# A larger set of groups gathered ahead in the node phase, an earlier interleave of their stores, and a later read of the slot numbers on the vector engine in the edge phase

A Trainium2 kernel in raw Bass, reviewed for correctness before it was run.

## The reference

~~~python
import numpy as np
import jax
import jax.numpy as jnp
def _softmax(x, axis=-1):
    return jax.nn.softmax(x, axis=axis)
def _gelu(x):
    return jax.nn.gelu(x, approximate=True)
def _silu(x):
    return jax.nn.silu(x)
def _sigmoid(x):
    return jax.nn.sigmoid(x)
def _layernorm(x, axis=-1, eps=1e-05):
    m = jnp.mean(x, axis=axis, keepdims=True)
    v = jnp.var(x, axis=axis, keepdims=True)
    return (x - m) / jnp.sqrt(v + eps)
def _scatter_add(tgt, idx, src, axis=0):
    return tgt.at[idx].add(src)
def _segment_sum(src, seg, n):
    return jax.ops.segment_sum(src, seg, n)
kernel_name = 'mk_gps_d1_gnn_r8_c4d255'
def setup_inputs(seed: int=0):
    np.random.seed(seed)
    _w = jnp.asarray
    def _rec_inputs():
        import jax
        import jax.numpy as jnp
        _gk = jax.random.key(seed)
        x = -0.0003713 + 1 * jax.random.normal(jax.random.fold_in(_gk, 1), (6250, 256), jnp.float32)
        _s = jax.random.randint(jax.random.fold_in(_gk, 2), (100000,), 0, 6250, jnp.int32)
        _d = jax.random.randint(jax.random.fold_in(_gk, 3), (100000,), 0, 6250, jnp.int32)
        _loop = jnp.arange(6250, dtype=jnp.int32)
        src = jnp.concatenate([_s, _d, _loop])
        dst = jnp.concatenate([_d, _s, _loop])
        _o = jnp.argsort(dst, stable=True)
        src = src[_o]
        dst = dst[_o]
        edge_attr_16 = -0.00010739 + 0.99994 * jax.random.normal(jax.random.fold_in(_gk, 12), (206250, 16), jnp.float32)
        edge_attr_4 = jax.random.uniform(jax.random.fold_in(_gk, 13), (206250, 4), jnp.float32, 0.0, 1)
        return (x, src, dst, edge_attr_16, edge_attr_4)
    x, src, dst, edge_attr_16, edge_attr_4 = _rec_inputs()
    def _L0_gnn_setup():
        import jax, jax.numpy as jnp
        import numpy as np
        N = 6250
        E = 100000
        IN_DIM = 256
        H = 8
        D = 32
        T = 4
        F = 16
        NEG_SLOPE = 0.2
        key = jax.random.key(seed)
        ks = jax.random.split(key, 9)
        feat = jax.random.normal(ks[0], (N, IN_DIM), dtype=jnp.float32)
        e_pro = jax.random.normal(ks[1], (E, F), dtype=jnp.float32)
        mask = jax.random.uniform(ks[2], (E, T), dtype=jnp.float32)
        W_n = jax.random.normal(ks[3], (IN_DIM, H * D), dtype=jnp.float32) * (1.0 / np.sqrt(IN_DIM))
        attn_l = jax.random.normal(ks[4], (H, D, T), dtype=jnp.float32) * 0.1
        attn_r = jax.random.normal(ks[5], (H, D, T), dtype=jnp.float32) * 0.1
        attn_m = jax.random.normal(ks[6], (H, F, T), dtype=jnp.float32) * 0.1
        src = jax.random.randint(ks[7], (E,), 0, N, dtype=jnp.int32)
        dst = jax.random.randint(ks[8], (E,), 0, N, dtype=jnp.int32)
        return {'feat': feat, 'e_pro': e_pro, 'mask': mask, 'W_n': W_n, 'attn_l': attn_l, 'attn_r': attn_r, 'attn_m': attn_m, 'src': src, 'dst': dst}
    _L0_gnn_all = _L0_gnn_setup()
    _L0_gnn_in = {k: v for k, v in _L0_gnn_all.items() if k in ('W_n', 'attn_l', 'attn_r', 'attn_m')}
    del _L0_gnn_all
    def _L0_mix_setup():
        import jax, jax.numpy as jnp
        import numpy as np
        HEADS = 8
        DIM_HEAD = 32
        SCALE = DIM_HEAD ** (-0.5)
        EPS = 1e-05
        def _layernorm_gamma(x, gamma):
            mu = jnp.mean(x, axis=-1, keepdims=True)
            var = jnp.var(x, axis=-1, keepdims=True)
            return (x - mu) * jax.lax.rsqrt(var + EPS) * gamma
        key = jax.random.key(seed)
        k1, k2, k3 = jax.random.split(key, 3)
        B, N, D = (8, 2048, 256)
        hidden = HEADS * DIM_HEAD
        x = jax.random.normal(k1, (B, N, D), dtype=jnp.float32)
        Wqkv = jax.random.normal(k2, (D, 3 * hidden), dtype=jnp.float32) * D ** (-0.5)
        Wout = jax.random.normal(k3, (hidden, D), dtype=jnp.float32) * hidden ** (-0.5)
        gamma = jnp.ones((D,), dtype=jnp.float32)
        return {'x': x, 'Wqkv': Wqkv, 'Wout': Wout, 'gamma': gamma}
    _L0_mix_all = _L0_mix_setup()
    _L0_mix_in = {k: v for k, v in _L0_mix_all.items() if k in ('Wqkv', 'Wout', 'gamma')}
    del _L0_mix_all
    def _L0_ffn_setup():
        import jax, jax.numpy as jnp
        import numpy as np
        BN_EPS = 0.001
        def _bn(h, g, b, m, v):
            return g * (h - m) * jax.lax.rsqrt(v + BN_EPS) + b
        key = jax.random.key(seed)
        ks = jax.random.split(key, 8)
        B, F, Df = (256, 64, 256)
        E, H, D = (8, 256, 256)
        s1 = 1.0 / np.sqrt(Df)
        s2 = 1.0 / np.sqrt(H)
        return {'x': jax.random.normal(ks[0], (B, F, Df), jnp.float32), 'Wr': jax.random.normal(ks[1], (Df, E), jnp.float32) * s1, 'br': jnp.zeros((E,), jnp.float32), 'W1': jax.random.normal(ks[2], (E, Df, H), jnp.float32) * s1, 'b1': jnp.zeros((E, H), jnp.float32), 'g1': jnp.ones((E, H), jnp.float32), 'be1': jnp.zeros((E, H), jnp.float32), 'm1': jnp.zeros((E, H), jnp.float32), 'v1': jnp.ones((E, H), jnp.float32), 'W2': jax.random.normal(ks[3], (E, H, H), jnp.float32) * s2, 'b2': jnp.zeros((E, H), jnp.float32), 'g2': jnp.ones((E, H), jnp.float32), 'be2': jnp.zeros((E, H), jnp.float32), 'm2': jnp.zeros((E, H), jnp.float32), 'v2': jnp.ones((E, H), jnp.float32), 'Wo': jax.random.normal(ks[4], (E, H, D), jnp.float32) * s2, 'bo': jnp.zeros((E, D), jnp.float32)}
    _L0_ffn_all = _L0_ffn_setup()
    _L0_ffn_in = {k: v for k, v in _L0_ffn_all.items() if k in ('Wr', 'br', 'W1', 'b1', 'g1', 'be1', 'm1', 'v1', 'W2', 'b2', 'g2', 'be2', 'm2', 'v2', 'Wo', 'bo')}
    del _L0_ffn_all
    return {'x': x, 'src': src, 'dst': dst, 'edge_attr_16': edge_attr_16, 'edge_attr_4': edge_attr_4, 'L0_gnn_W_n': _L0_gnn_in['W_n'], 'L0_gnn_attn_l': _L0_gnn_in['attn_l'], 'L0_gnn_attn_r': _L0_gnn_in['attn_r'], 'L0_gnn_attn_m': _L0_gnn_in['attn_m'], 'L0_mix_Wqkv': _L0_mix_in['Wqkv'], 'L0_mix_Wout': _L0_mix_in['Wout'], 'L0_mix_gamma': _L0_mix_in['gamma'], 'L0_ffn_Wr': _L0_ffn_in['Wr'], 'L0_ffn_br': _L0_ffn_in['br'], 'L0_ffn_W1': _L0_ffn_in['W1'], 'L0_ffn_b1': _L0_ffn_in['b1'], 'L0_ffn_g1': _L0_ffn_in['g1'], 'L0_ffn_be1': _L0_ffn_in['be1'], 'L0_ffn_m1': _L0_ffn_in['m1'], 'L0_ffn_v1': _L0_ffn_in['v1'], 'L0_ffn_W2': _L0_ffn_in['W2'], 'L0_ffn_b2': _L0_ffn_in['b2'], 'L0_ffn_g2': _L0_ffn_in['g2'], 'L0_ffn_be2': _L0_ffn_in['be2'], 'L0_ffn_m2': _L0_ffn_in['m2'], 'L0_ffn_v2': _L0_ffn_in['v2'], 'L0_ffn_Wo': _L0_ffn_in['Wo'], 'L0_ffn_bo': _L0_ffn_in['bo']}
def reference(x, src, dst, edge_attr_16, edge_attr_4, L0_gnn_W_n, L0_gnn_attn_l, L0_gnn_attn_r, L0_gnn_attn_m, L0_mix_Wqkv, L0_mix_Wout, L0_mix_gamma, L0_ffn_Wr, L0_ffn_br, L0_ffn_W1, L0_ffn_b1, L0_ffn_g1, L0_ffn_be1, L0_ffn_m1, L0_ffn_v1, L0_ffn_W2, L0_ffn_b2, L0_ffn_g2, L0_ffn_be2, L0_ffn_m2, L0_ffn_v2, L0_ffn_Wo, L0_ffn_bo):
    import jax
    import jax.numpy as jnp
    def _L0_gnn_ref(feat, e_pro, mask, W_n, attn_l, attn_r, attn_m, src, dst):
        import jax, jax.numpy as jnp
        import numpy as np
        N = 6250
        E = 100000
        IN_DIM = 256
        H = 8
        D = 32
        T = 4
        F = 16
        NEG_SLOPE = 0.2
        feat_src = (feat @ W_n).reshape(N, H, D)
        el = jnp.einsum('nhd,hdt->nht', feat_src, attn_l)
        er = jnp.einsum('nhd,hdt->nht', feat_src, attn_r)
        em = jnp.einsum('ef,hft->eht', e_pro, attn_m)
        left = jnp.einsum('eht,et->eh', el[src], mask)
        right = jnp.einsum('eht,et->eh', er[dst], mask)
        em_e = jnp.einsum('eht,et->eh', em, mask)
        e = (left + right + em_e) / 3.0
        e = jnp.where(e > 0, e, NEG_SLOPE * e)
        e_max = jax.ops.segment_max(e, dst, num_segments=N)
        e_exp = jnp.exp(e - e_max[dst])
        e_sum = jax.ops.segment_sum(e_exp, dst, num_segments=N)
        a = e_exp / e_sum[dst]
        msg = feat_src[src] * a[:, :, None]
        rst = jax.ops.segment_sum(msg, dst, num_segments=N)
        return rst.reshape(N, H * D)
    def _L0_mix_ref(x, Wqkv, Wout, gamma):
        import jax, jax.numpy as jnp
        import numpy as np
        HEADS = 8
        DIM_HEAD = 32
        SCALE = DIM_HEAD ** (-0.5)
        EPS = 1e-05
        def _layernorm_gamma(x, gamma):
            mu = jnp.mean(x, axis=-1, keepdims=True)
            var = jnp.var(x, axis=-1, keepdims=True)
            return (x - mu) * jax.lax.rsqrt(var + EPS) * gamma
        B, N, D = x.shape
        qkv = x @ Wqkv
        q, k, v = jnp.split(qkv, 3, axis=-1)
        def to_heads(t):
            return t.reshape(B, N, HEADS, DIM_HEAD).transpose(0, 2, 1, 3)
        q, k, v = map(to_heads, (q, k, v))
        q = jax.nn.softmax(q, axis=-1) * SCALE
        k = jax.nn.softmax(k, axis=2)
        context = jnp.einsum('bhnd,bhne->bhde', k, v)
        out = jnp.einsum('bhde,bhnd->bhne', context, q)
        out = out.transpose(0, 2, 1, 3).reshape(B, N, HEADS * DIM_HEAD)
        out = out @ Wout
        return _layernorm_gamma(out, gamma)
    def _L0_ffn_ref(x, Wr, br, W1, b1, g1, be1, m1, v1, W2, b2, g2, be2, m2, v2, Wo, bo):
        import jax, jax.numpy as jnp
        import numpy as np
        BN_EPS = 0.001
        def _bn(h, g, b, m, v):
            return g * (h - m) * jax.lax.rsqrt(v + BN_EPS) + b
        feat = jnp.mean(x, axis=0)
        w = jax.nn.softmax(feat @ Wr + br, axis=-1)
        h = jnp.einsum('bfd,edh->bfeh', x, W1) + b1
        h = jax.nn.relu(_bn(h, g1, be1, m1, v1))
        h = jnp.einsum('bfeh,ehk->bfek', h, W2) + b2
        h = jax.nn.relu(_bn(h, g2, be2, m2, v2))
        y = jnp.einsum('bfeh,ehd->bfed', h, Wo) + bo
        return jnp.einsum('bfed,fe->bfd', y, w)
    xn = _layernorm(x, axis=-1)
    x = x + _L0_gnn_ref(xn, edge_attr_16, edge_attr_4, L0_gnn_W_n, L0_gnn_attn_l, L0_gnn_attn_r, L0_gnn_attn_m, src, dst) + _L0_mix_ref(xn[None], L0_mix_Wqkv, L0_mix_Wout, L0_mix_gamma)[0]
    x = x + _L0_ffn_ref(_layernorm(x, axis=-1)[None], L0_ffn_Wr, L0_ffn_br, L0_ffn_W1, L0_ffn_b1, L0_ffn_g1, L0_ffn_be1, L0_ffn_m1, L0_ffn_v1, L0_ffn_W2, L0_ffn_b2, L0_ffn_g2, L0_ffn_be2, L0_ffn_m2, L0_ffn_v2, L0_ffn_Wo, L0_ffn_bo)[0]
    return x
_drawn_inputs = setup_inputs
def setup_inputs(seed=0):
    import zlib
    import numpy as np
    out = dict(_drawn_inputs(seed))
    spreads = {'L0_mix_gamma': (1.0, 0.2),
     'L0_ffn_br': (0.0, 0.341),
     'L0_ffn_b1': (0.0, 0.407),
     'L0_ffn_g1': (1.0, 0.2),
     'L0_ffn_be1': (0.0, 0.422),
     'L0_ffn_m1': (0.0, 0.403),
     'L0_ffn_v1': (1.0, 0.6),
     'L0_ffn_b2': (0.0, 0.287),
     'L0_ffn_g2': (1.0, 0.2),
     'L0_ffn_be2': (0.0, 0.307),
     'L0_ffn_m2': (0.0, 0.296),
     'L0_ffn_v2': (1.0, 0.6),
     'L0_ffn_bo': (0.0, 0.1)}
    factors = {'edge_attr_16': 3.168,
     'edge_attr_4': 2.792,
     'L0_gnn_attn_r': 3.562,
     'L0_gnn_attn_m': 3.044}
    for name, (base, spread) in spreads.items():
        noise = np.random.default_rng([zlib.crc32(name.encode()), seed]).standard_normal(out[name].shape)
        drawn = base * np.exp(spread * noise) if base else spread * noise
        out[name] = jnp.asarray(drawn.astype(out[name].dtype))
    for name, factor in factors.items():
        out[name] = (out[name] * factor).astype(out[name].dtype)
    return out
~~~

## The kernel before

This version passed the check below.

Parts that the change does not touch are left out, as marked.

~~~python
from contextlib import ExitStack
from functools import partial
import concourse.bass as bass
from concourse import mybir
F32 = mybir.dt.float32
BF16 = mybir.dt.bfloat16
I32 = mybir.dt.int32
U16 = mybir.dt.uint16
F32R = mybir.dt.float32r
ALU = mybir.AluOpType
ACT = mybir.ActivationFunctionType
AX_X = mybir.AxisListType.X
RMAX = bass.bass_isa.ReduceOp.max
P = 128
N = 6250
NT = -(-N // P)
NP = NT * P
LAST = N - (NT - 1) * P
D = 256
KD = D // P
H = 8
DH = D // H
T = 4
HT = H * T
F = 16
E = 206250
C = 8
GE = C * P
G = -(-E // GE)
EP = G * GE
PAD_DST = 8191
V = G + NT - 1
VK = -(-V // P)
VP = VK * P
ROW = D + HT
HW = DH + 1
SUMS = H * HW + H
K = V // 2
SLOTS = 4
GSLOTS = 7
NEAR = 8
PRE = 30
EARLY = 16
AHEAD = [0, 1] + [8 + i * (G - 8) // (PRE - 2) for i in range(PRE - 2)]
XB = 4
XC = 7
BEFORE = 3
NEG = -1.0e30
SLOPE = 0.2
THIRD = 1.0 / 3.0
FIRST = 6
LEAD = 5
LN_EPS = 1e-5
BN_EPS = 1e-3
SCALE = DH ** -0.5
X = 8
EL = EP // P
class Kit:
    def __init__(self, nc, ctx):
        self.nc, self.ctx = nc, ctx
    def sb(self, name, shape, dt=F32):
        return self.ctx.enter_context(self.nc.sbuf_tensor(name, shape, dt))
    def ps(self, name, shape, dt=F32):
        return self.ctx.enter_context(self.nc.psum_tensor(name, shape, dt))
    def sem(self, name):
        return self.ctx.enter_context(self.nc.semaphore(name))
def row_of(t, n=1):
    return bass.ds(t, n)
def settle(eng):
    eng.nop(nofuse=True)
def later(t):
    return not (isinstance(t, int) and t < 2)
def tiles(eng, *stages, between=None, unrolled=False, at=(), start=None):
    def step(t, s):
        for body, lag in stages:
            if isinstance(t, int) and not 0 <= t - lag < NT:
                continue
            body(t - lag, (s + lag) % 2)
    for t in range(5):
        step(t, t % 2)
        if start and t == 0:
            start()
    if between:
        between()
    if unrolled:
        for t in range(5, NT):
            step(t, t % 2)
            if t in at:
                at[t]()
    else:
        with eng.Fori(0, (NT - 5) // 2) as k:
            for u in (0, 1):
                step(k * 2 + (5 + u), (5 + u) % 2)
    for t in range(NT, NT + max(lag for _, lag in stages)):
        step(t, t % 2)
class Constants:
    def __init__(self, nc, ctx):
        kit = Kit(nc, ctx)
        self.ident = kit.sb("ident", [P, P])
        self.identb = kit.sb("identb", [P, P], BF16)
        self.pcol_i = kit.sb("pcol_i", [P, 1], I32)
        self.bdm = kit.sb("bdm", [C * F, C * HT])
def phase_nodes(nc, io, scr, kept_on):
    with ExitStack() as ctx:
        kit = Kit(nc, ctx)
        sb, ps, sem = kit.sb, kit.ps, kit.sem
        with ExitStack() as early:
            d_em, dn_em, d_lin, dp_lin = (
                early.enter_context(nc.sbuf_tensor(n, [P, EL], I32)) for n in ("d_em", "dn_em", "d_lin", "dp_lin"))
            dm = early.enter_context(nc.sbuf_tensor("dm", [P, EL], F32))
            d16 = early.enter_context(nc.sbuf_tensor("d16", [P, EL], U16))
            pen = early.enter_context(nc.sbuf_tensor("pen", [P, EL], BF16))
            gcol, gcol_t, gcol_n = (early.enter_context(nc.sbuf_tensor(n, [P, 2], I32)) for n in ("gcol", "gcol_t", "gcol_n"))
            gcol_b = early.enter_context(nc.sbuf_tensor("gcol_b", [P, 2], F32))
            grow, grow_n = (early.enter_context(nc.sbuf_tensor(n, [1, G - 1], I32)) for n in ("grow", "grow_n"))
            vrow = early.enter_context(nc.sbuf_tensor("vrow", [P, VP], I32))
            vrow_f = early.enter_context(nc.sbuf_tensor("vrow_f", [P, VP], F32))
            passed = early.enter_context(nc.sbuf_tensor("passed", [P, 2, VP], BF16))
            ones = early.enter_context(nc.sbuf_tensor("ones", [P, P], BF16))
            group_i, tile_i, quot, slot, upto = (
                early.enter_context(nc.sbuf_tensor(n, [1, VP], I32)) for n in ("group_i", "tile_i", "quot", "slot", "upto"))
            tile_f = early.enter_context(nc.sbuf_tensor("tile_f", [1, VP], F32))
        with ExitStack() as early:
            er3 = early.enter_context(nc.sbuf_tensor("er3", [P, NT, 3 * HT], BF16))
        ktile = sb("ktile", [P, NT, D])
        with ExitStack() as early:
            trow = early.enter_context(nc.sbuf_tensor("trow", [P, XB, ROW], F32))
            wcat = early.enter_context(nc.sbuf_tensor("wcat", [P, KD, D + 2 * HT], F32))
            wnT = early.enter_context(nc.sbuf_tensor("wnT", [P, KD, D], F32))
            bd = early.enter_context(nc.sbuf_tensor("bd", [P, KD, 2 * HT], F32))
            xin = early.enter_context(nc.sbuf_tensor("xin", [P, XB, D], F32))
# ... lines 132 to 155 left out
        qrs = sb("qrs", [P, NT, H])
        pidx = sb("pidx", [P, PRE * C], I32)
        cen = sb("cen", [P, P])
        rstd_x = sb("rstd_x", [P, NT])
# ... lines 160 to 213 left out
        derived = sem("e_derived")
        passed_ok = sem("e_passed_ok")
        counted = sem("e_counted")
        visits_ok = sem("e_visits_ok")
        stored = sem("e_stored")
        STORED = 10 + C
        ZEROED, UNIT, READY = 2, 11, 13
        REST = G - 1 - P
        block = ctx.enter_context(nc.Block())
        def flat(t, at):
            return t[:, row_of(at), :].rearrange("p a n -> p (a n)")
        @block.sync
        def _(sp):
            def load_x(t):
                if t >= XB:
                    sp.wait_ge(stats, t - XB + 1)
                sp.dma_start(xin[:, t % XB, :], io["x"][t]).then_inc(x_in[t % XB], 16)
            def load_xT(c):
                if c >= 2:
                    sp.wait_ge(xT_in[c % 2], 16 * (c // 2))
                sp.dma_start(xq[:, c * XC:(c + 1) * XC, :], io["xT"][:, c * XC:(c + 1) * XC, :]).then_inc(xT_in[c % 2], 16)
            def load_xs(first, last):
                for t in range(first, last):
                    load_x(t)
                    if t % XC == XB and t // XC + 2 < NT // XC:
                        load_xT(t // XC + 2)
            sp.dma_start(wnT[:, :, :], io["W_nT"].rearrange("(c p) n -> p c n", p=P)).then_inc(weights_in, 16)
            sp.dma_start(wcat[:, :, 0:D], io["W_n"].rearrange("(c p) n -> p c n", p=P)).then_inc(weights_in, 16)
            sp.wait_ge(made, ZEROED)
            for h in range(H):
                rows = slice(DH * (h % 4), DH * (h % 4) + DH)
                sp.dma_start(bd[rows, h // 4, T * h:T * h + T], io["attn_l"][h]).then_inc(weights_in, 16)
            load_x(0)
            load_xT(0)
            for t in range(1, XB):
                load_x(t)
            load_xT(1)
            late = [
                (wqkv[:, :, :], io["Wqkv"].rearrange("(c p) n -> p c n", p=P)),
                (wout[:, :, :], io["Wout"].rearrange("(c p) n -> p c n", p=P)),
                (gamma[:, :], io["gamma"].rearrange("(a n) -> a n", a=1).broadcast_to([P, D])),
            ]
            for dst, name in ((d_em, "dst_em"), (dn_em, "dst_next_em"), (d_lin, "dst_lin"), (dp_lin, "dst_prev_lin")):
                sp.dma_start(dst[:, :], io[name].rearrange("(p n) -> p n", p=P)).then_inc(dst_in, 16)
            first = io["group_first"]
            sp.dma_start(gcol[:, 0:1], first[0:P].rearrange("(p a) -> p a", a=1)).then_inc(dst_in, 16)
            sp.dma_start(gcol[0:REST, 1:2], first[P:G - 1].rearrange("(p a) -> p a", a=1)).then_inc(dst_in, 16)
            sp.dma_start(grow[:, :], first.rearrange("(a n) -> a n", a=1)).then_inc(dst_in, 16)
            load_xs(XB, NT // 2)
            for dst, src in late:
                sp.dma_start(dst, src).then_inc(late_in, 16)
            sp.dma_start(pidx[:, :], io["src_ahead"]).then_inc(late_in, 16)
            for c in range(C):
                sp.dma_start(bdm[F * c:F * c + F, HT * c:HT * c + HT].rearrange("f (h t) -> f h t", h=H),
                             io["attn_m"].rearrange("h f t -> f h t")).then_inc(stored, 16)
            sp.wait_ge(derived, 1)
            sp.dma_start(scr["dm"].rearrange("g p c -> (g p c)").rearrange("(q n) -> q n", q=P),
                         dm[:, :]).then_inc(stored, 16)
            sp.wait_ge(derived, 2)
            sp.dma_start(scr["dst16"].rearrange("(p n) -> p n", p=P), d16[:, :]).then_inc(stored, 16)
            sp.wait_ge(derived, 3)
            sp.dma_start(scr["pen"][0:EP].rearrange("(p n) -> p n", p=P), pen[:, :]).then_inc(stored, 16)
            sp.dma_start(scr["pen"][EP:EP + 1].rearrange("(p n) -> p n", p=1), pen[0:1, 0:1]).then_inc(stored, 16)
            load_xs(NT // 2, 3 * NT // 4)
            sp.wait_ge(visits_ok, 1)
            for name, row in (("visit_group", group_i), ("visit_tile", tile_i), ("visit_tile_f", tile_f),
                              ("visit_slot", slot), ("visit_ready", upto), ("group_visit", grow)):
                sp.dma_start(scr[name].rearrange("(a n) -> a n", a=1), row[:, :]).then_inc(stored, 16)
            load_xs(3 * NT // 4, NT)
            def store_ahead(i):
                sp.wait_ge(staged[i % 2], 16 * C * (i // 2 + 1))
                sp.dma_start(scr["ahead"][i], stage[:, i % 2, :, :].rearrange("p c n -> p (c n)")) \
                    .then_inc(ahead_out[i % 2], 16)
            for i in range(EARLY):
                store_ahead(i)
            sp.wait_ge(er_step, 5)
            sp.dma_start(scr["er"], er3[:, :, :]).then_inc(stored, 16)
            sp.wait_ge(kmaxb_ok, 1)
            def reload(t, s):
                if t >= XB:
                    sp.wait_ge(mixf_ok, t - XB + 1)
                sp.dma_start(xre[:, t % XB, :], io["x"][t]).then_inc(x_in[t % XB], 16)
            def store_mix(t, s):
                sp.wait_ge(mixf_ok, t + 1)
                sp.dma_start(scr["xmix"][t], mixf[:, t % XB, :]).then_inc(mix_out[t % XB], 16)
            turns = dict(zip(range(6, NT, 4), range(EARLY, PRE)))
            tiles(sp, (reload, 0), (store_mix, 3), unrolled=True, at={t: partial(store_ahead, i) for t, i in turns.items()})
            for i in range(EARLY + len(turns), PRE):
                store_ahead(i)
            for i in range(2):
                sp.wait_ge(ahead_out[i], 16 * len(range(i, PRE, 2)))
            sp.wait_ge(stored, 16 * (STORED + 1))
            for i in range(XB):
                sp.wait_ge(mix_out[i], 16 * len(range(i, NT, XB)))
        @block.gpsimd
        def _(pool):
            pool.memset(bd[:, :, :], 0.0).then_inc(made, 1)
            pool.memset(bdm[:, :], 0.0).then_inc(made, 1)
            pool.memset(ident[:, :], 0.0).then_inc(made, 1)
            pool.memset(cen[:, :], 1.0 / D).then_inc(made, 1)
            pool.memset(eps[:, :], LN_EPS).then_inc(made, 1)
            pool.memset(vtile[:, :, D:D + 1], 1.0).then_inc(made, 1)
            pool.iota(grow_n[:, :], pattern=[[1, G - 1]], base=1, channel_multiplier=0).then_inc(made, 1)
            pool.iota(gcol_n[:, :], pattern=[[P, 2]], base=1, channel_multiplier=1).then_inc(made, 1)
            pool.iota(vrow[:, :], pattern=[[1, VP]], base=0, channel_multiplier=0).then_inc(made, 1)
            pool.memset(ones[:, :], 1.0).then_inc(made, 1)
            pool.iota(pcol_i[:, :], pattern=[[0, 1]], base=0, channel_multiplier=1).then_inc(made, 1)
            pool.wait_ge(made, UNIT)
            pool.affine_select(out=ident[:, :], in_=ident[:, :], compare_op=ALU.not_equal, fill=1.0,
                               base=0, pattern=[[-1, P]], channel_multiplier=1).then_inc(made, 1)
            pool.affine_select(out=vtile[:, NT - 1, D:D + 1], in_=vtile[:, NT - 1, D:D + 1], compare_op=ALU.is_ge,
                               fill=0.0, base=LAST - 1, pattern=[[0, 1]],
                               channel_multiplier=-1).then_inc(made, 1)
            pool.wait_ge(made, READY)
            pool.tensor_copy(identb[:, :], ident[:, :]).then_inc(made, 1)
            def store_table(t, s):
                pool.wait_ge(trow_ok, t * 2 + 1)
                pool.dma_start(scr["table"][t], trow[:, t % XB, :]).then_inc(table_out[t % XB], 16)
            tiles(pool, (store_table, 0), unrolled=True)
            pool.wait_ge(late_in, 16 * 4)
            for i in range(XB):
                pool.wait_ge(table_out[i], 16 * len(range(i, NT, XB)))
            def gather_ahead(i):
                if i >= 2:
                    pool.wait_ge(ahead_out[i % 2], 16 * (i // 2))
                for c in range(C):
                    pool.indirect_dma_start(
                        out=stage[:, i % 2, c, :], out_offset=None, in_=scr["table_rows"],
                        in_offset=bass.IndirectOffsetOnAxis(ap=pidx[:, i * C + c:i * C + c + 1], axis=0),
                    ).then_inc(staged[i % 2], 16)
            for i in range(PRE):
                gather_ahead(i)
        @block.scalar
        def _(act):
            act.wait_ge(made, ZEROED)
            for h in range(H):
                rows = slice(DH * (h % 4), DH * (h % 4) + DH)
                act.dma_start(bd[rows, h // 4, HT + T * h:HT + T * h + T], io["attn_r"][h]).then_inc(weights_in, 16)
            act.wait_ge(attn_w, 1)
            for k in range(KD):
                act.copy(wcat[:, k, D:D + 2 * HT], ps_ft[k][:, 0:2 * HT]).then_inc(attn_wc, 1)
            act.wait_ge(made, UNIT)
            def spread(t, s):
                act.wait_ge(var_ok, t + 1)
                act.activation(rstd_x[:, t:t + 1], mv[:, s, 1:2], ACT.Sqrt, bias=eps[:, 0:1]).then_inc(std, 1)
            def keep_row(t, s):
                act.wait_ge(proj, t + 1)
                act.wait_ge(rstd_ok, t + 1)
                if t >= XB:
                    act.wait_ge(table_out[t % XB], 16 * (t // XB))
                act.mul(trow[:, t % XB, :], ps_ft[s][:, 0:ROW], rstd_x[:, t:t + 1]).then_inc(trow_ok, 1)
                act.mul(er_f[:, t, :], ps_ft[s][:, ROW:ROW + HT], rstd_x[:, t:t + 1]).then_inc(trow_ok, 1)
            tiles(act, (spread, 0), (keep_row, 2), unrolled=True)
            act.wait_ge(stored, 16 * STORED)
            act.wait_ge(made, READY)
            def keep(t, s):
                act.wait_ge(qkv, t + 1)
                settle(act)
                act.mul(flat(ktile, t), ps_qk[s][:, D:2 * D], rstd_x[:, row_of(t)]).then_inc(kept, 1)
                act.mul(flat(xq, t), ps_qk[s][:, 0:D], rstd_x[:, row_of(t)]).then_inc(kept, 1)
                act.mul(vtile[:, row_of(t), 0:D].rearrange("p a n -> p (a n)"), ps_v[s][:, 0:D],
                        rstd_x[:, row_of(t)]).then_inc(kept, 1)
            def exp_q(t, s):
                act.wait_ge(qsub, t + 1)
                settle(act)
                act.activation(flat(xq, t), flat(xq, t), ACT.Exp).then_inc(qexp, 1)
            tiles(act, (keep, 0), (exp_q, 1))
            def exp_k(t, s):
                act.wait_ge(ksub, t + 1)
                act.activation(kexp[:, t % XB, :], kexp[:, t % XB, :], ACT.Exp).then_inc(kexp_ok, 1)
            tiles(act, (exp_k, 0), unrolled=True)
# ... lines 385 to 394 left out
        def _(dve):
# ... lines 396 to 454 left out
            tiles(dve, (measure, 0), (norm, 1), unrolled=True,
                  at={5: edge_tables, 20: visit_rows, 38: center_late}, start=center_weights)
            def heads(t):
                return xq[:, row_of(t), :].rearrange("p a (h d) -> p (a h) d", h=H)
# ... lines 459 to 548 left out
        def _(pe):
# ... lines 550 to 560 left out
            pe.wait_ge(centered, KD)
            def part(t, at, k):
                return t[:, row_of(at), k * P:k * P + P].rearrange("p a n -> p (a n)")
            def project(t, s):
                pe.wait_ge(xT_in[t // XC % 2], 16 * (t // XC // 2 + 1))
# ... lines 566 to 576 left out
            def mean_late():
# ... lines 578 to 584 left out
                last.then_inc(mean_ps, 1)
            tiles(pe, (project, 0), unrolled=True, at={14: count_visits, 36: mean_late})
            pe.wait_ge(centered, 3 * KD)
            def project_qkv(t, s):
# ... lines 589 to 640 left out
def phase_edges(nc, io, scr, kept_on):
    with ExitStack() as ctx:
# ... lines 643 to 715 left out
        LOADS = 12
        block = ctx.enter_context(nc.Block())
        def known(k, low):
            return isinstance(k, int) and k < low
        def pairs(eng, step, after):
# ... lines 721 to 731 left out
        def _(sp):
# ... lines 733 to 751 left out
            def loads(k, s):
                at = [(of_visit(vg, k * 2 + j, G - 1), of_visit(vt, k * 2 + j, NT - 1)) for j in range(2)]
                if not (isinstance(k, int) and k < SLOTS):
                    sp.wait_ge(mend_ok, k - (SLOTS - 1))
                    sp.wait_ge(z_mm, k - (SLOTS - 1))
                    settle(sp)
                for j in range(2):
                    load(*at[j], s, j)
            def store(w, q, j):
                t = of_visit(vt, w * 2 + j, NT - 1)
                sp.wait_ge(acc_ok, w * 2 + (j + 1))
                settle(sp)
                if j == 1:
                    sp.wait_ge(acc_out[2 * q], (w - q) * 8 + 16)
                elif not known(w, 1):
                    sp.wait_ge(acc_out[2 * (1 - q) + 1], w * 8 + q * 8)
                settle(sp)
# ... lines 769 to 772 left out
            def step(k, s):
                if not known(k, 3):
                    store(k - 3, (s + 1) % 2, 1)
                if not (isinstance(k, int) and k + SLOTS >= K):
                    loads(k + SLOTS, s)
                if not (known(k, 2) or isinstance(k, int) and k >= K + 2):
                    store(k - 2, s % 2, 0)
            pairs(sp, step, 3)
# ... lines 781 to 817 left out
        def _(act):
            def heads(t, col):
                return t[:, col:col + HW]
            def one_hot(k, s, j):
                act.wait_ge(oh_ps, k * 2 + (j + 1))
                if not known(k, SLOTS):
                    act.wait_ge(sums, k * 2 - (2 * SLOTS - 2))
                act.copy(oh[:, s, j, :, :], ps_o[:, 0:C, :]).then_inc(oh_ok, 1)
            def take_sums(w, j):
                act.wait_ge(dd_ok, w * 3 + (j + 2))
                act.activation(sc[:, j, :, :], dd[:, j, :, :], ACT.Exp, scale=THIRD).then_inc(sc_ok, 1)
                act.wait_ge(sc_ok, w * 2 + (j + 1))
                if not known(w, 1):
                    act.wait_ge(acc_ok, w * 2 - (1 - j))
                for h in range(H):
                    cols = slice(h * HW, h * HW + HW)
                    act.mul(tmp[:, j, cols], ps_s[j][:, cols], sc[:, j, 1, h:h + 1]).then_inc(tmp_ok, 1)
            def rescale(w, q, j):
                new, old = 2 * q + j, (2 * q + j + 3) % 4
                if j == 1 or not known(w, 1):
                    act.wait_ge(acc_ok, w * 2 + j)
                for h in range(H):
# ... lines 840 to 851 left out
            def step(k, s):
                merging = not known(k, 2)
                more = not (isinstance(k, int) and k + 1 >= K)
                if merging:
# ... lines 856 to 869 left out
        def _(dve):
# ... lines 871 to 881 left out
            def select(k, s):
                q = s % 2
                dve.wait_ge(in_[s], loaded(k, s))
                if not known(k, 2):
                    dve.wait_ge(oh_ps, k * 2 - 2)
                for j in range(2):
                    dve.tensor_scalar(ohT[:, q, j, :], d16r[:, s, j, :], nodeid[:, row_of(k * 2 + j)], None,
                                      ALU.is_equal).then_inc(ohT_ok, 1)
            def logits(k, s):
                q2 = 2 * C
                dve.wait_ge(z_mm, k + 1)
                dve.tensor_tensor(
                    zm[:, :].rearrange("p (c h t) -> p c h t", c=q2, h=H),
                    ps_z[:, :].rearrange("p (c h t) -> p c h t", c=q2, h=H),
                    a4[:, s, :, :].rearrange("p j (c t) -> p (j c) t", t=T).unsqueeze(2).broadcast_to([P, q2, H, T]),
                    ALU.mult).then_inc(zm_ok, 1)
            def over_terms(k):
                dve.wait_ge(zm_ok, k + 1)
                dve.tensor_reduce(lg[:, :], zm[:, :].rearrange("p (n t) -> p n t", t=T), AX_X, ALU.add).then_inc(lg_ok, 1)
            def leak(k):
                dve.wait_ge(lg_ok, k + 1)
                for j in range(2):
                    one = lg[:, j * C * H:(j + 1) * C * H].rearrange("p (c h) -> p c h", h=H)
                    dve.scalar_tensor_tensor(e[:, :].rearrange("p (c j h) -> p c j h", j=2, h=H)[:, :, j, :], one, SLOPE,
                                             one, ALU.mult, ALU.max).then_inc(e_ok, 1)
            def absent(w):
                dve.wait_ge(sums, w * 2 + 2)
                dve.tensor_scalar(absn[:, :, :], ps_s2[:, :, 0:H * HW].rearrange("p j (h w) -> p j h w", w=HW)[:, :, :, DH],
                                  0.5, NEG, ALU.is_lt, ALU.mult).then_inc(small, 1)
            def group_maxima(w):
                dve.wait_ge(small, w * 2 + 1)
                dve.tensor_tensor(gmax[:, :, :], ps_s2[:, :, H * HW:SUMS], absn[:, :, :], ALU.add).then_inc(small, 1)
            def maxima_of(b):
                return acc[:, b, H * HW:SUMS]
            def new_maximum(w, q, j):
                if not known(w, 2):
                    dve.wait_ge(acc_out[2 * q + j], (w - q) * 8)
                dve.scalar_tensor_tensor(maxima_of(2 * q + j), maxima_of((2 * q + j + 3) % 4), fresh[:, row_of(w * 2 + j)],
                                         gmax[:, j, :], ALU.add, ALU.max).then_inc(max_ok, 1)
            def old_below(w, q, j):
                dve.scalar_tensor_tensor(dd[:, j, 0, :], maxima_of((2 * q + j + 3) % 4), fresh[:, row_of(w * 2 + j)],
                                         maxima_of(2 * q + j), ALU.add, ALU.subtract).then_inc(dd_ok, 1)
            def group_below(q):
                dve.tensor_tensor(dd[:, :, 1, :], gmax[:, :, :], acc[:, 2 * q:2 * q + 2, H * HW:SUMS],
                                  ALU.subtract).then_inc(dd_ok, 1)
            def join(w, q, j):
                dve.wait_ge(tmp_ok, w * (2 * H) + (j + 1) * H)
                dve.wait_ge(scaled, w * (2 * H) + (j + 1) * H)
                dve.tensor_tensor(acc[:, 2 * q + j, 0:H * HW], acc[:, 2 * q + j, 0:H * HW], tmp[:, j, :],
                                  ALU.add).then_inc(acc_ok, 1)
            def slot_of(k, j):
                return dve.value_load(vslot[0:1, row_of(k * 2 + j)], min_val=0, max_val=GSLOTS - 1)
            def messages(k, s, j, at):
                b = 2 * (s % 2) + j
                dve.wait_ge(p_ok, k * 2 + 1)
                m4 = msg[:, b, :, 0:H * HW].rearrange("p c (h w) -> p c h w", w=HW)
                dve.tensor_tensor(m4[:, :, :, 0:DH],
                                  gat[:, row_of(at), :, 0:D].rearrange("p a c (h d) -> p (a c) h d", h=H),
                                  ps_p.rearrange("p (c j h) -> p c j h", j=2, h=H)[:, :, j, :].unsqueeze(3)
                                  .broadcast_to([P, C, H, DH]),
                                  ALU.mult).then_inc(msg_ok, 1)
            def scans(k, s):
                dve.wait_ge(eT_ps, k + 1)
                dve.tensor_tensor_scan(ps_e[0:2 * H, 0:GE], penr[:, s, 0:GE], ps_e[0:2 * H, 0:GE], NEG,
                                       ALU.add, ALU.max).then_inc(runf_ok, 1)
                if not known(k, 1):
                    dve.wait_ge(m_ps, k)
                dve.wait_ge(runf_ok, k + 1)
                dve.tensor_tensor_scan(runm[:, ::-1], penr[:, s, GE:0:-1], ps_e[0:2 * H, GE - 1::-1], NEG,
                                       ALU.add, ALU.max).then_inc(runm_ok, 1)
            def differences(k, s):
                q = s % 2
                dve.wait_ge(m_ps, k + 1)
                dve.tensor_tensor(dlt[:, q, :], e[:, :], ps_m[:, 0:2 * C * H], ALU.subtract).then_inc(dlt_ok, 1)
                dve.tensor_tensor(msg[:, 2 * q:2 * q + 2, :, H * HW:SUMS],
                                  ps_m[:, 0:2 * C * H].rearrange("p (c j h) -> p j c h", j=2, h=H),
                                  dme[:, s, :, :].unsqueeze(3).broadcast_to([P, 2, C, H]),
                                  ALU.mult).then_inc(mend_ok, 1)
            select(0, 0)
            select(1, 1)
            logits(0, 0)
            def step(k, s):
                alive = not (isinstance(k, int) and k >= K)
                merging = not (known(k, 2) or isinstance(k, int) and k >= K + 2)
                w, q = k - 2, s % 2
                if not known(k, 1) and not (isinstance(k, int) and k > K):
                    at = [slot_of(k - 1, j) for j in range(2)]
                if alive:
                    over_terms(k)
                if not known(k, 3):
                    join(k - 3, 1 - q, 1)
                if alive:
                    leak(k)
                if merging:
                    absent(w)
                    group_maxima(w)
                    dve.wait_ge(small, w * 2 + 2)
                    new_maximum(w, q, 0)
                    dve.wait_ge(max_ok, w * 2 + 1)
                    new_maximum(w, q, 1)
                    old_below(w, q, 0)
                    dve.wait_ge(max_ok, w * 2 + 2)
                    group_below(q)
                    old_below(w, q, 1)
                if not known(k, 1) and not (isinstance(k, int) and k > K):
                    messages(k - 1, (s - 1) % SLOTS, 0, at[0])
                    messages(k - 1, (s - 1) % SLOTS, 1, at[1])
                if alive:
                    scans(k, s)
                if alive:
                    dve.wait_ge(runm_ok, k + 1)
                if merging:
                    join(w, q, 0)
                if not (isinstance(k, int) and k + 2 >= K):
                    select(k + 2, (s + 2) % SLOTS)
                if not (isinstance(k, int) and k + 1 >= K):
                    logits(k + 1, (s + 1) % SLOTS)
                if alive:
                    differences(k, s)
            pairs(dve, step, 3)
        @block.tensor
        def _(pe):
            pe.wait_ge(tables_in, 16 * 5)
            def turn_one_hot(k, s, j):
                if j == 1 or not known(k, 1):
                    pe.wait_ge(oh_ok, k * 2 + j)
                settle(pe)
                for c in range(C):
                    last = pe.transpose(ps_o[:, c, :], ohT[:, s % 2, j, c * P:(c + 1) * P], identb[:, :])
                last.then_inc(oh_ps, 1)
            def edge_terms(k, s):
                if not known(k, 1):
                    pe.wait_ge(zm_ok, k)
                for j in range(2):
                    pe.matmul(ps_z[:, j * C * HT:(j + 1) * C * HT], a16[:, s, j, :], bdm[:, :], start=(j == 0), stop=False,
                              skip_group_check=True)
                for j in range(2):
                    for c in range(C):
                        for part in range(3):
                            pe.matmul(ps_z[:, (j * C + c) * HT:(j * C + c + 1) * HT],
                                      ohT[:, s % 2, j, c * P:(c + 1) * P],
                                      er3[:, s, j, part * HT:(part + 1) * HT], start=False,
                                      stop=False, skip_group_check=True)
            def slots_of(k):
                at = [pe.value_load(vslot[0:1, row_of(k * 2 + j)], min_val=0, max_val=GSLOTS - 1) for j in range(2)]
                return at, pe.value_load(vready[0:1, row_of(k * 2 + 1)], min_val=1, max_val=G)
            def source_terms(at, groups):
                pe.wait_ge(ready, groups)
                for j in range(2):
                    last = pe.matmul(ps_z[:, j * C * HT:(j + 1) * C * HT].rearrange("p (c n) -> p c n", c=C), ident[:, :],
                                     gat[:, row_of(at[j]), :, D:ROW].rearrange("p a c n -> p (a c) n"),
                                     start=False, stop=True, skip_group_check=True)
                last.then_inc(z_mm, 1)
            def turn_logits(k, s):
                pe.wait_ge(e_ok, k * 2 + 2)
                if not known(k, 1):
                    pe.wait_ge(runm_ok, k)
                for c in range(C):
                    last = pe.transpose(ps_e[0:2 * H, c * P:(c + 1) * P], e[:, c * 2 * H:(c + 1) * 2 * H], ident[:, :])
                last.then_inc(eT_ps, 1)
            def turn_maxima(k, s):
                pe.wait_ge(runm_ok, k + 1)
                if not known(k, 1):
                    pe.wait_ge(mend_ok, k)
                    pe.wait_ge(msg_ok, k * 2)
                settle(pe)
                for c in range(C):
                    last = pe.transpose(ps_m[:, c * 2 * H:(c + 1) * 2 * H], runm[0:2 * H, c * P:(c + 1) * P],
                                        ident[0:2 * H, 0:2 * H])
                last.then_inc(m_ps, 1)
            def segment_sums(k, s, j, chunks):
                if chunks[0] == 0:
                    pe.wait_ge(msg_ok, k * 2 + (j + 1))
                    pe.wait_ge(p_ok, k * 2 + 2)
                    pe.wait_ge(mend_ok, k + 1)
                    pe.wait_ge(oh_ok, k * 2 + (j + 1))
                    if not known(k, 1):
                        pe.wait_ge(tmp_ok, k * (2 * H) - (1 - j) * H)
                for c in chunks:
# ... lines 1061 to 1070 left out
            def step(k, s):
                alive = not (isinstance(k, int) and k >= K)
                more = not (isinstance(k, int) and k + 1 >= K)
                summing = not known(k, 1) and not (isinstance(k, int) and k > K)
                s1, s0 = (s + 1) % SLOTS, (s - 1) % SLOTS
                if alive:
# ... lines 1077 to 1084 left out
                if more:
                    at, groups = slots_of(k + 1)
                    turn_one_hot(k + 1, s1, 1)
                if summing:
                    segment_sums(k - 1, s0, 1, range(0, BEFORE))
                if more:
                    source_terms(at, groups)
                if alive:
                    turn_maxima(k, s)
# ... lines 1094 to 1096 left out
def phase_ffn(nc, io, scr, kept_on):
    B = 4
    NB = -(-NT // B)
    with ExitStack() as ctx:
# ... lines 1101 to 1185 left out
        ORDER = [(0, 0), (0, 1), (1, 0), (0, 2), (1, 1), (1, 2)] + [(x, i) for x in range(2, X) for i in range(3)]
        PARTS = {part: n + 1 for n, part in enumerate(ORDER)}
        def halves(n):
            return -(-n // 2)
        FULL = NT // B
# ... lines 1191 to 1511 left out
INPUTS = {
    "x": ((NT, P, D), F32), "xT": ((P, NT, D), F32), "W_n": ((D, D), F32), "W_nT": ((D, D), F32),
    "attn_l": ((H, DH, T), F32), "attn_r": ((H, DH, T), F32), "attn_m": ((H, F, T), F32),
    "Wqkv": ((D, 3 * D), F32), "Wout": ((D, D), F32), "gamma": ((D,), F32),
    "src": ((P, G * C), I32), "src_ahead": ((P, PRE * C), I32), "a4": ((G, P, C * T), F32), "a16": ((G, C * F, P), F32),
    "dst_em": ((EP,), I32), "dst_next_em": ((EP,), I32), "dst_lin": ((EP,), I32),
    "dst_prev_lin": ((EP,), I32), "group_first": ((G - 1,), I32),
# ... lines 1519 to 1521 left out
SCRATCH = {
# ... lines 1523 to 1525 left out
    "visit_slot": ((VP,), I32), "visit_ready": ((VP,), I32), "group_visit": ((G - 1,), I32),
    "acc": ((NT, P, SUMS), F32), "ahead": ((PRE, P, C * ROW), F32),
}
def build(nc):
    io = {n: nc.dram_tensor(f"in_{n}", s, dt, kind="ExternalInput").ap() for n, (s, dt) in INPUTS.items()}
    io["out"] = nc.dram_tensor("out", (N, D), F32, kind="ExternalOutput").ap()
    scr = {n: nc.dram_tensor(f"scratch_{n}", s, dt).ap() for n, (s, dt) in SCRATCH.items()}
# ... lines 1533 to 1538 left out
def lay_out(i):
# ... lines 1540 to 1558 left out
    laid = {
        "x": xp.reshape(NT, P, D),
        "xT": xp.reshape(NT, P, KD, P).transpose(3, 0, 2, 1).reshape(P, NT, D), "W_nT": np.asarray(i["L0_gnn_W_n"]).T,
        "src": edges(i["src"]).reshape(G * C, P).T,
        "src_ahead": edges(i["src"]).reshape(G, C, P)[AHEAD].reshape(PRE * C, P).T,
        "a4": edges(i["edge_attr_4"]).reshape(G, C, P, T).transpose(0, 2, 1, 3).reshape(G, P, C * T),
        "a16": edges(i["edge_attr_16"]).reshape(G, C, P, F).transpose(0, 1, 3, 2).reshape(G, C * F, P),
# ... lines 1566 to 1583 left out
~~~

## The change

The change raises the number of edge groups whose source rows are gathered during the node phase from 30 to 32, so the edge phase has fewer gathers of its own. Eighteen of the staged groups are now stored before the mix loop. The remaining stores are interleaved with the mix loop every four tiles, starting two tiles sooner. In the edge phase, the vector engine reads its gather slot numbers after the reduction and leaky step instead of at the top of the step, so the register loads do not delay the first vector work.

~~~diff
--- before.py
+++ after.py
@@ -38,10 +38,10 @@
 K = V // 2
 SLOTS = 4
 GSLOTS = 7
 NEAR = 8
-PRE = 30
-EARLY = 16
+PRE = 32
+EARLY = 18
 AHEAD = [0, 1] + [8 + i * (G - 8) // (PRE - 2) for i in range(PRE - 2)]
 XB = 4
 XC = 7
 BEFORE = 3
@@ -295,9 +295,9 @@
                 sp.dma_start(xre[:, t % XB, :], io["x"][t]).then_inc(x_in[t % XB], 16)
             def store_mix(t, s):
                 sp.wait_ge(mixf_ok, t + 1)
                 sp.dma_start(scr["xmix"][t], mixf[:, t % XB, :]).then_inc(mix_out[t % XB], 16)
-            turns = dict(zip(range(6, NT, 4), range(EARLY, PRE)))
+            turns = dict(zip(range(4, NT, 4), range(EARLY, PRE)))
             tiles(sp, (reload, 0), (store_mix, 3), unrolled=True, at={t: partial(store_ahead, i) for t, i in turns.items()})
             for i in range(EARLY + len(turns), PRE):
                 store_ahead(i)
             for i in range(2):
@@ -963,16 +963,16 @@
             def step(k, s):
                 alive = not (isinstance(k, int) and k >= K)
                 merging = not (known(k, 2) or isinstance(k, int) and k >= K + 2)
                 w, q = k - 2, s % 2
-                if not known(k, 1) and not (isinstance(k, int) and k > K):
-                    at = [slot_of(k - 1, j) for j in range(2)]
                 if alive:
                     over_terms(k)
                 if not known(k, 3):
                     join(k - 3, 1 - q, 1)
                 if alive:
                     leak(k)
+                if not known(k, 1) and not (isinstance(k, int) and k > K):
+                    at = [slot_of(k - 1, j) for j in range(2)]
                 if merging:
                     absent(w)
                     group_maxima(w)
                     dve.wait_ge(small, w * 2 + 2)
~~~

## The check

The check is the build for the chip, then a run in the instruction-level simulator with its race detector on. The run must end, and the outputs must be finite and agree with the reference within bounds. The ways it can end:

A. it passes
B. a data race: two accesses to the same memory (SBUF, PSUM or DRAM) that nothing orders, a PSUM bank conflict among them
C. a semaphore race: a wait that different increments can meet, or an increment or clear that is not ordered with a wait and can change what the wait sees
D. deadlock or hang: instructions wait on each other for ever, whether the build finds the cycle, the simulator stops, or the run times out
E. NaN or inf turns up in an output or on the way
F. wrong values: finite, but they differ from the reference by more than the check allows
G. a read of memory that was never written or still holds another tile's data, or an access out of bounds
H. the build refuses the kernel: no space, an operand or instruction that the hardware rules do not allow, or a check of the builder such as low-precision accumulation
I. the chip stops the program with an error

## The review, before the run

**Constants.** `N = 6250` gives `NT = 49`. `E = 206250` gives `G = 202`, `V = 250` and `K = 125`. The new `AHEAD` ends at `8 + 29*194//30 = 195`, below 202. Its step is about 6.5, so no group repeats. `src_ahead`, `pidx`, `scr["ahead"]` and the layout code all take their sizes from `PRE`. `pidx` grows by 64 bytes per partition. The full SBUF sum cannot be seen, so a refusal for space stays slightly possible.

**Vector engine move.** `at` is still set under the same condition as the two `messages(k - 1, ...)` calls, and before them. The moved `value_load` reads `vslot`, which the step does not write. `over_terms`, `join` and `leak` do not use `at`. No semaphore count changes. Safe.

**Early stores.** `store_ahead(0..17)` now runs before `er_step` and `kmaxb_ok`. Gather `i` needs only `ahead_out[i % 2] >= 16 * (i // 2)`, the table stores and `late_in >= 64`. `late_in` gets exactly four DMAs, issued earlier. ACT's wait for `16 * STORED` is met earlier too: 8 `bdm` + 4 table + 6 visit stores = 18. Nothing circular here.

**Interleaved stores: the place that deserves least trust.** `turns = dict(zip(range(4, NT, 4), range(EARLY, PRE)))` has keys 4, 8, ..., 48. Those twelve keys map to stores 18 to 29. The tail loop starts at `EARLY + len(turns) = 30` and issues 30 and 31. All 14 late stores look covered on paper.

`tiles` consults `at` only in `for t in range(5, NT): step(t, t % 2); if t in at: at[t]()`. The first five tiles come from `for t in range(5): step(t, t % 2)`, which calls only `start` and never looks at `at`. Key 4 is therefore never visited. `store_ahead(18)` is not issued, yet `len(turns)` counts it as done. The old first key was 6, inside the visited range, so the old schedule dropped nothing.

The semaphores on the two stage halves then go as follows.

- Half 0 has received stores 0, 2, ..., 16. That is nine stores, so `ahead_out[0] = 144`.
- Gather 18 needs 144 and runs. Half 0 has then seen ten gathers, so `staged[0] = 10 * 128 = 1280`.
- Gather 19 needs `ahead_out[1] >= 144`, met by stores 1, 3, ..., 17. It runs, and `store_ahead(19)` at tile 8 also passes.
- Gather 20 waits for `ahead_out[0] >= 160`. The tenth store on that half should have been store 18, so the value stays at 144. The pool queue stops there.
- At tile 12, SP enters `store_ahead(20)`, which waits for `staged[0] >= 16 * 8 * 11 = 1408`. The value stays at 1280 because gather 20 is behind the pool's wait.

SP waits for the pool and the pool waits for SP. SP also issues no `reload` past tile 12, so the engines of the mix loop starve and the block cannot end. The closing wait `ahead_out[0] >= 256` could not be met either.

**Races and values.** The stage halves remain guarded in both directions. The missing store makes the guard stricter and does not let a gather overwrite unread data. `scr["ahead"][18]` would be unwritten when the edge phase reads it, but execution does not get that far. The arithmetic is untouched, so numerics are not a concern.

**Chances.** A 2%, B 1%, C 1%, D 92%, E 0%, F 1%, G 1%, H 2%, I 0%.

Forecast: D.

## The result

The version deadlocked.

~~~text
DeadlockException: Deadlock detected!
simulate(): machine quiescent with 8 timeline(s) still parked — deadlock:
  core 0 I-1089: parked on SemWait { wait: SyncWait { sync_type: semaphore, id: 156, ant_name: Some("n_ahead_out0"), wait_mode: sem_ge_imm, wait_value: Some(160), wait_reg: None }, receive_overhead_ns: 8 }
  core 0 I-1992: parked on SemWait { wait: SyncWait { sync_type: semaphore, id: 114, ant_name: Some("n_var_ok"), wait_mode: sem_ge_reg, wait_value: None, wait_reg: Some("Activation_tmp_1989") }, receive_overhead_ns: 8 }
  core 0 I-1994: parked on DeviceAcquire { device: Engine { engine: Activation, component: WAIT_STAGE }, role: OTHER, parts: DeviceParts { mask: 65535, mode: 0 } }
  core 0 I-286: parked on SemWait { wait: SyncWait { sync_type: semaphore, id: 154, ant_name: Some("n_staged0"), wait_mode: sem_ge_imm, wait_value: Some(1408), wait_reg: None }, receive_overhead_ns: 0 }
  core 0 I-2918: parked on SemWait { wait: SyncWait { sync_type: semaphore, id: 110, ant_name: Some("n_x_in1"), wait_mode: sem_ge_imm, wait_value: Some(256), wait_reg: None }, receive_overhead_ns: 7 }
  core 0 I-2920: parked on DeviceAcquire { device: Engine { engine: DVE, component: WAIT_STAGE }, role: OTHER, parts: DeviceParts { mask: 65535, mode: 0 } }
  core 0 I-2922: parked on DeviceAcquire { device: Engine { engine: DVE, component: WAIT_STAGE }, role: OTHER, parts: DeviceParts { mask: 65535, mode: 0 } }
  core 0 I-4241: parked on SemWait { wait: SyncWait { sync_type: semaphore, id: 118, ant_name: Some("n_turn_ok"), wait_mode: sem_ge_imm, wait_value: Some(19), wait_reg: None }, receive_overhead_ns: 12 }
  Core 0: PL waits for SP, SP waits for PL.
  The program has branches, so an instruction said to be still to come may never run.
  Core 0: PL is stuck at I-1089 (RegisterMove, just before kernel.py:340): n_ahead_out0 (Sem156) is 144 and must be >= 160. SP I-286 (DMACopy, kernel.py:285) would add 16, but SP is stuck at it; 5 more instructions would add to it.
  Core 0: SP is stuck at I-286 (DMACopy, kernel.py:285): n_staged0 (Sem154) is 1280 and must be >= 1408. PL I-1090 (DMACopy, kernel.py:340) would add 16, but comes 1 instruction after I-1089, where PL is stuck; 47 more instructions would add to it.
  Core 0: PE is stuck at I-4241 (EventSemaphore, just before kernel.py:637): n_turn_ok (Sem118) is 18 and must be >= 19. ACT I-1988 (TensorCopy, kernel.py:389) adds 1 on each pass of its loop, and ACT is stuck in that loop at I-1992; 1 more instruction would add to it.
[cut]
~~~

## The repair

A later version passed the same check. Against the failing version:

~~~diff
--- before.py
+++ after.py
@@ -290,19 +290,19 @@
             sp.dma_start(scr["er"], er3[:, :, :]).then_inc(stored, 16)
             sp.wait_ge(kmaxb_ok, 1)
             def reload(t, s):
                 if t >= XB:
                     sp.wait_ge(mixf_ok, t - XB + 1)
                 sp.dma_start(xre[:, t % XB, :], io["x"][t]).then_inc(x_in[t % XB], 16)
             def store_mix(t, s):
                 sp.wait_ge(mixf_ok, t + 1)
                 sp.dma_start(scr["xmix"][t], mixf[:, t % XB, :]).then_inc(mix_out[t % XB], 16)
-            turns = dict(zip(range(4, NT, 4), range(EARLY, PRE)))
+            turns = dict(zip(range(5, NT, 4), range(EARLY, PRE)))
             tiles(sp, (reload, 0), (store_mix, 3), unrolled=True, at={t: partial(store_ahead, i) for t, i in turns.items()})
             for i in range(EARLY + len(turns), PRE):
                 store_ahead(i)
             for i in range(2):
                 sp.wait_ge(ahead_out[i], 16 * len(range(i, PRE, 2)))
             sp.wait_ge(stored, 16 * (STORED + 1))
             for i in range(XB):
                 sp.wait_ge(mix_out[i], 16 * len(range(i, NT, XB)))
         @block.gpsimd
~~~

## Why

**The lines.** The cause is `turns = dict(zip(range(4, NT, 4), range(EARLY, PRE)))`, read together with `tiles`. With `NT = 49`, `EARLY = 18` and `PRE = 32` the keys are 4, 8, ..., 48, and they carry stores 18 to 29.

`tiles` runs tiles 0 to 4 in `for t in range(5): step(t, t % 2)`, which besides `step` calls only `start`. It consults `at` only inside `for t in range(5, NT)`, so key 4 is never looked up. Store 18 is not delayed; it is absent from the program. The tail loop starts at `EARLY + len(turns)`, which is 30, and so counts store 18 as issued.

**Code order.**

- On SP, stores 0 to 17 come first. In the mix loop, key 8 gives store 19 after tile 8 and key 12 gives store 20 after tile 12. Inside store 20, `sp.wait_ge(staged[i % 2], 16 * C * (i // 2 + 1))` stands before the DMA that increments `ahead_out[0]`.
- On the pool queue, gathers run from 0 upward. Inside gather 20, `pool.wait_ge(ahead_out[i % 2], 16 * (i // 2))` stands before the eight indirect DMAs that increment `staged[0]`.

**Arithmetic.**

- Stores 0, 2, ..., 16 leave `ahead_out[0]` at 9 × 16 = 144.
- Gather 18 needs 144 and runs. Even gathers 0 to 18 leave `staged[0]` at 10 × 128 = 1280.
- Gather 20 needs `ahead_out[0]` at 160. Store 18 should have supplied the last 16. The next increment left in the program is store 20's.
- Store 20 needs `staged[0]` at 16 × 8 × 11 = 1408, which gather 20 would supply.

The pool waits for SP's store 20, and SP waits for the pool's gather 20. The tool prints these numbers: `n_ahead_out0 (Sem156) is 144 and must be >= 160` and `n_staged0 (Sem154) is 1280 and must be >= 1408`.

Its counts confirm the missing store. I-286 plus "5 more instructions" make six increments of `ahead_out[0]` still to come: stores 20, 22, 24, 26, 28 and 30. A delayed store 18 would have made seven. I-1090 plus "47 more instructions" make 48, which is six gathers of eight DMAs.

**The other stuck engines.** I-2918, which its neighbours I-2920 and I-2922 on DVE's wait stage place on the vector engine, waits for `n_x_in1` to reach 256. The first pass loads tiles 1, 5, ..., 45 on that semaphore, which gives 192. Reloads 1, 5, 9 and 13 then give 256, so the wait is for the reload of tile 13. SP would issue that just after the store at which it is stuck. TensorE and ScalarE are held inside the same block; the full chain to them passes through lines left out above.

**The repair.** It changes one line, to `range(5, NT, 4)`. The keys become 5, 9, ..., 45, eleven of them, all inside the range where `at` is consulted. They carry stores 18 to 28, and the tail issues 29, 30 and 31. All 32 stores exist, store 18 is issued after tile 5 and brings `ahead_out[0]` to 160, and gather 20 can run. This is a cure, since the missing transfer and its increment are back.

The repair leaves `PRE = 32`, `EARLY = 18` and the later `slot_of` call as they are, and that version passed. Those three edits therefore do not by themselves cause the deadlock.

Letting `tiles` consult `at` in its first five tiles as well would also issue store 18 (not run). The evidence does not show what any of these schedules costs in time.

## On a chip

A chip would hang as well, because the missing store is missing from the program itself and each of the two queues waits on a semaphore value whose next increment stands behind the other queue's wait. This rests on the code's counts and on the Trainium skill's "Debugging Trainium Hangs", which names an unsatisfiable set of semaphore waits as a cause of hangs; it was not run on a chip.

## The review in hindsight

The review found the fault and chose the right letter. The deciding step was comparing the dictionary's keys with the range in which the helper reads them: "Key 4 is therefore never visited. `store_ahead(18)` is not issued, yet `len(turns)` counts it as done." Just before that it had noted that the 14 late stores "look covered on paper", and it went on to ask where `at` is consulted.

It then followed both stage halves to the stopping point and gave 144 against 160 and 1280 against 1408, the four numbers the tool printed. It also placed SP at store 20 after tile 12 and concluded that no later `reload` would be issued, which agrees with the vector engine's wait for the reload of tile 13. It judged the moved `value_load` safe and found nothing wrong with the larger `PRE` beyond a slight chance of a refusal for space, and the repaired version kept both and passed. No real flaw shows in the argument.

## What to carry to other kernels

When work is attached to a loop by a dictionary of trip numbers, check every key against the trips on which the helper really looks the dictionary up; a peeled prologue may not look at all. A key outside that range can drop its work with no error at that point, and code that counts `len` of the dictionary still treats it as done. After changing such a schedule, list each item as issued early, inside the loop or in the tail, then set the increments it makes against every wait on both sides of the buffer.
